# A change to a kernel

A Trainium2 kernel in raw Bass. Each change is traced through the code before it is run; then its result is given, and at the end why.

## The inputs

From the reference program:

~~~python
kernel_name = 'mk_perceiver_d2_seqx_r8_e969d4'
~~~

The reference program's inputs, by name, type and shape:

~~~text
x: float32 [16, 64, 256]
ctx_512: float32 [16, 128, 64]
L0_xattn_Wq: float32 [2048, 256]
L0_xattn_w_kc_q: float32 [16, 128, 192]
L0_xattn_w_kc_kv: float32 [16, 128, 64]
L0_xattn_W_qr: float32 [16, 192, 64]
L0_xattn_W_kr: float32 [16, 64, 64]
L0_xattn_Wo: float32 [256, 2048]
L0_attn_Wq: float32 [256, 256]
L0_attn_Wk: float32 [256, 256]
L0_attn_Wv: float32 [256, 256]
L0_attn_Wo: float32 [256, 256]
L0_ffn_SU_ug: float32 [256]
L0_ffn_SU_dp: float32 [1024]
L0_ffn_Wscale_ug: float32 [2048]
L0_ffn_Wscale_dp: float32 [256]
L0_ffn_W_up: float32 [1024, 256]
L0_ffn_W_gate: float32 [1024, 256]
L0_ffn_W_down: float32 [256, 1024]
L1_xattn_Wq: float32 [256, 256]
L1_xattn_Wkv_expand: float32 [512, 64]
L1_xattn_Wout: float32 [256, 256]
L1_attn_W_qkv: float32 [8192, 256]
L1_attn_W_z: float32 [4096, 256]
L1_attn_W_a: float32 [32, 256]
L1_attn_W_b: float32 [32, 256]
L1_attn_conv_w: float32 [8192, 4]
L1_attn_A_log: float32 [32]
L1_attn_dt_bias: float32 [32]
L1_attn_norm_w: float32 [128]
L1_attn_W_out: float32 [256, 4096]
L1_ffn_gate_w: float32 [32, 256]
L1_ffn_Wg: float32 [32, 96, 256]
L1_ffn_Wu: float32 [32, 96, 256]
L1_ffn_Wd: float32 [32, 256, 96]
~~~

## The kernel

This version passes the check below. Parts that the changes do not touch are left out, as marked.

~~~python
import numpy as np
import concourse.bass as bass
from concourse import mybir
from contextlib import ExitStack
F32 = mybir.dt.float32
ALU = mybir.AluOpType
ACT = mybir.ActivationFunctionType
AX = mybir.AxisListType
P = 128
B, S, D = 16, 64, 256
TILES = B * S // P
DC = D // P
L, DCTX = 128, 64
# ... lines 14 to 26 left out
def shape_constants():
# ... lines 28 to 34 left out
    def rope(length, dim):
        inv = (np.float32(1.0) / np.float32(10000.0) ** (np.arange(0, dim, 2, dtype=np.float32) / np.float32(dim))).astype(np.float32)
        f = np.arange(length, dtype=np.float32)[:, None] * inv[None, :]
        return np.repeat(np.sin(f), 2, axis=-1), np.repeat(np.cos(f), 2, axis=-1)
# ... lines 39 to 54 left out
    sq, cq = rope(S, CQ)
# ... lines 56 to 60 left out
    sk, ck = rope(L, DCTX)
    sk = sk * np.where(np.arange(DCTX) < DCTX // 2, -1.0, 1.0)
# ... lines 63 to 68 left out
def build(nc, d, out):
    root = ExitStack()
    with root:
# ... lines 72 to 93 left out
        kvT = sb(root, "kvT", [2 * DCTX, B, L])
        W2 = sb(root, "W2", [P, H0 // 2, D])
        yA = kvT[:, :, :].rearrange("p b l -> p (b l)").rearrange("p (c n) -> p c n", c=4)
        flow = W2[:, :, :].rearrange("p g n -> p (g n)").rearrange("p (k f n) -> p k f n", k=2, f=2)
        acc, th = flow[:, 0, :, :], flow[:, 1, :, :]
        PS = root.enter_context(nc.psum_tensor("PS", [P, 8, 512], F32))
# ... lines 100 to 108 left out
        kvr = sb(mid, "kvr", [P, B, DCTX])
        ctT = sb(mid, "ctT", [DCTX, TILES, 2, S])
        TTd = nc.dram_tensor("queries_scratch", (DCTX, B, H0, S), F32, kind="Internal").ap()
        weights = (aw, xw, xkv, ug, dn, wsd, su, sud) = tuple(
            sb(mid, name, shape) for name, shape in
            (("aw", [P, DC, 4 * D]), ("xw", [P, DC, 2 * D]), ("xkv", [DCTX, 2 * D]), ("ug", [P, DC, 2 * INTER]), ("dn", [P, IC, D]),
             ("wsd", [P, D]), ("su", [P, DC]), ("sud", [P, IC])))
        q = {n: nc.alloc_semaphore("queries_" + n) for n in ("st1", "tl0", "tl1", "tl2", "tl3")}
        phase1(nc, d, sb, semaphores, C, over, X, HT, PS, con, carrier, bn, mv, ve, rstd, hn, kvr, kvT, ctT, TTd, W2, weights, early, b1, q)
        phase2(nc, d, sb, semaphores, C, over, each, X, HT, PS, carrier, bn, mv, ve, rstd, hn, kvr, kvT, ctT, TTd, W2, weights, early, yA, acc, th, b1, q)
# ... lines 119 to 122 left out
def phase1(nc, d, sb, semaphores, C, over, X, HT, PS, con, carrier, bn, mv, ve, rstd, hn, kvr, kvT, ctT, TTd, W2, weights, early, b1, q):
    KW = D + CQ + DCTX + D
    RW = CQ + DCTX
    TILE_BANK = (2, 3, 2, 3, 5, 6, 5, 6)
    with ExitStack() as ctx:
        aw, xw, xkv, ug, dn, wsd, su, sud = weights
        cxT, cxr = (b1[:, k, :].rearrange("p (b l) -> p b l", l=L) for k in range(2))
        cx, cr = (b1[:, 2, k * 1024:(k + 1) * 1024].rearrange("p (b c) -> p b c", c=DCTX) for k in range(2))
        wsu = b1[:, 3, :]
        wk = sb(ctx, "wk", [P, 2, KW])
        wr = sb(ctx, "wr", [P, 2, RW])
        cw = sb(ctx, "cw", [P, 2, DC, 3 * P])
        mw = sb(ctx, "mw", [P, 2, 3, DCTX])
        ra = sb(ctx, "ra", [P, 2, 512])
        rb = sb(ctx, "rb", [P, 2, 512])
        rc = sb(ctx, "rc", [P, 2, 512])
        rd = sb(ctx, "rd", [P, 2, 512])
        re = sb(ctx, "re", [P, 2, 512])
        rf = sb(ctx, "rf", [P, 2, 512])
        sw = sb(ctx, "sw", [P, 2, 512])
        rot = sb(ctx, "rot", [P, 2, 3, 512])
        tts = sb(ctx, "tts", [P, 2, 512])
        s = semaphores(ctx, "xa xb cons ctx ctt w0 w1 ug next kv kvd stats norm root turned hT cf wf cs ms ws "
                            "q0 q1 sw0 sw1 prod0 prod1 last0 last1 rope0 rope1 t0 t1 ts0 ts1 st0 dnw prep ugd", "p1_")
        PAIRS0 = H0 // 2
        def qbank(f, t):
            return 2 + 3 * f + t
        def view(ap):
            return ap.rearrange("p (b s) -> p b s", s=S)
        with nc.Block() as block:
            @block.sync
            def _(sp):
                def load(h):
                    if h > 1:
                        sp.wait_ge(s["wf"], h // 2)
                    sp.dma_start(wk[:, h % 2, :], d["l0x_k"][h:h + 1, :, :].rearrange("a p n -> (a p) n")).then_inc(s[f"w{h % 2}"], 16)
                    sp.dma_start(wr[64 * (h % 2):64 * (h % 2) + R0, h // 2 % 2, :], d["l0x_r"][h:h + 1, :, :].rearrange("a p n -> (a p) n")).then_inc(s[f"w{h % 2}"], 16)
                def store(u, f):
                    sp.wait_ge(s[f"ts{f}"], u + 1)
                    for c in range(2):
                        b = f * 8 + c * 4
                        sp.dma_start(TTd[:, b:b + 4, 2 * u:2 * u + 2, :].rearrange("p b h s -> p b (h s)"),
                                     tts[64 * c:64 * c + DCTX, f, :].rearrange("p (b n) -> p b n", b=4)).then_inc(s["st0"] if f == 0 else q["st1"], 16)
                def load_queries():
                    sp.wait_ge(s["st0"], PAIRS0 * 32)
                    sp.wait_ge(s["kv"], 2)
                    sp.wait_ge(s["prep"], 7)
                    sp.wait_ge(s["ugd"], DC)
                    for t in range(4):
                        for r in range(2):
                            sp.dma_start(b1[64 * r:64 * r + DCTX, t, :].rearrange("p (b n) -> p b n", b=2)[:, :, 0:512],
                                         TTd[:, 2 * t:2 * t + 2, 8 * r:8 * r + 8, :].rearrange("p b h s -> p b (h s)")).then_inc(q[f"tl{t}"], 16)
                def ahead(u):
                    if u == 0:
                        sp.dma_start(dn[:, :, :], d["ffn_dn"]).then_inc(s["dnw"], 16)
                        sp.dma_start(wsd[:, :], d["ffn_wsd"].partition_broadcast(P)).then_inc(s["dnw"], 16)
                    if u == 1:
                        sp.dma_start(wsu[:, :], d["ffn_ws"].partition_broadcast(P)).then_inc(s["ug"], 16)
                        sp.dma_start(su[:, :], d["ffn_su"]).then_inc(s["next"], 16)
                        sp.dma_start(sud[:, :], d["ffn_sud"]).then_inc(s["dnw"], 16)
                    if u == 2:
                        sp.dma_start(ug[:, :, :], d["ffn_ug"]).then_inc(s["ug"], 16)
# ... lines 185 to 191 left out
                        first = d["gdn_w"][0:1, :, :].rearrange("a p n -> (a p) n")
                        sp.dma_start(wab[:, :, :], d["gdn_ab"]).then_inc(s["next"], 16)
                        sp.dma_start(al[:, :], d["gdn_al"].partition_broadcast(P)).then_inc(s["next"], 16)
                        sp.dma_start(dtb[:, :], d["gdn_dt"].partition_broadcast(P)).then_inc(s["next"], 16)
                        sp.dma_start(nw[:, :], d["gdn_nw"]).then_inc(s["next"], 16)
                        for h in range(2):
                            sp.dma_start(taps0[:, h, :], d["gdn_w"][h:h + 1, :, 8 * D:].rearrange("a p n -> (a p) n")).then_inc(s["next"], 16)
                        for at, w in ((0, kq0[:, :]), (2 * D, v0[:, :]), (4 * D, z0[:, :]), (6 * D, out0[:, :, :].rearrange("p c n -> p (c n)"))):
                            sp.dma_start(w, first[:, at:at + 2 * D]).then_inc(s["next"], 16)
                half = TILES // 2
                x = d["x"].rearrange("(n b) s c -> (b s) n c", b=2)
                sp.dma_start(X[:, 0:half, :], x[:, 0:half, :]).then_inc(s["xa"], 16)
                sp.dma_start(con[:, :], d["consts"]).then_inc(s["cons"], 16)
                sp.dma_start(X[:, half:TILES, :], x[:, half:TILES, :]).then_inc(s["xb"], 16)
                load(0)
                load(1)
                for r in (slice(0, DCTX), slice(DCTX, 2 * DCTX)):
                    sp.dma_start(cxT[r, :, :], d["ctxT"]).then_inc(s["ctx"], 16)
                    sp.dma_start(cxr[r, :, :], d["ctxT_rolled"]).then_inc(s["ctx"], 16)
                sp.dma_start(cx[:, :, :], d["ctx"]).then_inc(s["ctx"], 16)
                sp.dma_start(cr[:, :, :], d["ctx_rolled"]).then_inc(s["ctx"], 16)
                sp.dma_start(ctT[:, :, :, :].rearrange("p t b s -> p (t b) s"), d["ctxT"][:, :, 0:S]).then_inc(s["ctt"], 16)
                load(2)
                load(3)
                for u in range(PAIRS0):
                    ahead(u)
                    store(u, 0)
                    if u + 2 < PAIRS0:
                        load(2 * u + 4)
                        load(2 * u + 5)
                    if u == PAIRS0 - 1:
                        sp.wait_ge(s["ctt"], 16)
                        sp.wait_ge(s["next"], 14 * 16)
                        load_queries()
                    store(u, 1)
            @block.tensor
            def _(pe):
                def turn(t):
                    pe.wait_ge(s["norm"], t + 1)
                    if t >= 2 and t % 4 >= 2:
                        pe.wait_ge(s["hT"], t - 1)
                    for c in range(DC):
                        mm = pe.transpose(PS[:, TILE_BANK[t], c * P:(c + 1) * P], hn[:, t % 4, c * P:(c + 1) * P], C("ident"))
                    mm.then_inc(s["turned"], 1)
                def fold(h):
                    p = h % 2
                    pe.wait_ge(s[f"w{p}"], (h // 2) * 32 + 32)
                    if h > 0:
                        pe.wait_ge(s["cs"], h)
                    for c in range(DC):
                        mm = pe.matmul(PS[:, 0, c * CQ:(c + 1) * CQ], wk[:, p, c * P:(c + 1) * P],
                                       wk[:, p, D:D + CQ], start=True, stop=True)
                    mm.then_inc(s["cf"], 1)
                def fold_pair(u):
                    if u > 0:
                        pe.wait_ge(s["ws"], u)
                    for t in range(3):
                        for r in range(2):
                            rows = slice(64 * r, 64 * r + R0)
                            mm = pe.matmul(PS[rows, 1, t * DCTX:(t + 1) * DCTX], wr[rows, u % 2, t * 64:(t + 1) * 64], wr[rows, u % 2, CQ:RW],
                                           start=True, stop=True)
                    for r in range(2):
                        mm = pe.matmul(PS[64 * r:64 * r + DCTX, 1, D:2 * D], wk[:, r, D + CQ:D + CQ + DCTX],
                                       wk[:, r, D + CQ + DCTX:KW], start=True, stop=True)
                    mm.then_inc(s["wf"], 1)
                def queries(u, f):
                    if f == 0:
# ... lines 259 to 267 stand in the diff
                    mm.then_inc(s[f"q{f}"], 1)
                def keys(u, f):
                    if f == 0:
                        pe.wait_ge(s["ms"], u + 1)
                    pe.wait_ge(s[f"rope{f}"], u * 3 + 3)
                    for t in range(3):
                        for c in range(2):
                            for r in range(2):
                                rows = slice(64 * r, 64 * r + 64)
                                mm = pe.matmul(PS[64 * c:64 * c + DCTX, qbank(f, r), 0:256], mw[rows, u % 2, t, :],
                                               rot[rows, f, t, c * 256:(c + 1) * 256], start=(t == 0), stop=(t == 2))
                    mm.then_inc(s[f"t{f}"], 1)
                pe.wait_ge(s["cons"], 16)
                for t in range(4):
                    turn(t)
                fold(0)
                fold(1)
                fold_pair(0)
                for u in range(PAIRS0):
                    queries(u, 0)
# ... lines 288 to 301 stand in the diff
                    a.wait_ge(s["turned"], t + 1)
                    a.activation(HT[:, :, t * P:(t + 1) * P], PS[:, TILE_BANK[t], 0:D].rearrange("p (c n) -> p c n", c=DC),
                                 ACT.Copy).then_inc(s["hT"], 1)
                def folded(h):
                    u, p = h // 2, h % 2
# ... lines 307 to 316 stand in the diff
                        a.wait_ge(s[f"rope{f}"], u * 3)
                    x = PS[:, qbank(f, 2), :]
                    for to, of in ((0, 32), (32, 0), (64, 96), (96, 64)):
                        y = a.activation(sw[to:to + 32, f, :], x[of:of + 32, :], ACT.Copy)
                    y.then_inc(s[f"sw{f}"], 1)
                def keep_keys(u, f):
                    a.wait_ge(s[f"t{f}"], u + 1)
                    if u > 0:
                        a.wait_ge((s["st0"], q["st1"])[f], u * 32)
                    a.activation(tts[:, f, :].rearrange("p (b r s) -> p r b s", b=4, r=2),
                                 PS[:, qbank(f, 0):qbank(f, 0) + 2, 0:256].rearrange("p r (b s) -> p r b s", b=4), ACT.Copy).then_inc(s[f"ts{f}"], 1)
                for t in range(4):
# ... lines 329 to 346 stand in the diff
                for t in range(TILES):
                    g.wait_ge(s["stats"], t * 3 + 3)
                    g.tensor_tensor(rstd[:, t % 4, :], ve[:, t % 4, :], C("mhalf")[:, 0:1], ALU.pow).then_inc(s["root"], 1)
                g.wait_ge(s["ug"], 32)
                for k in range(DC):
                    g.tensor_tensor(ug[:, k, :], ug[:, k, :], wsu[:, :], ALU.mult).then_inc(s["ugd"], 1)
                g.wait_ge(s["prep"], 7)
                g.tensor_tensor(dn[:, :, :], dn[:, :, :], over(wsd[:, :], IC), ALU.mult)
            @block.vector
            def _(v):
                def norm_stats(t):
                    p = t % 4
                    v.bn_stats(bn[:, p, :], X[:, t, :]).then_inc(s["stats"], 1)
                    v.wait_ge(s["stats"], t * 3 + 1)
                    v.memset(carrier[:, :], 0.0)
                    v.bn_aggr(mv[:, p, :], bn[:, p, :]).then_inc(s["stats"], 1)
                    v.wait_ge(s["stats"], t * 3 + 2)
                    v.tensor_scalar(ve[:, p, :], mv[:, p, 1:2], 1e-5, None, ALU.add).then_inc(s["stats"], 1)
                def norm_apply(t):
                    p = t % 4
                    if t >= 4:
                        v.wait_ge(s["turned"], t - 3)
                    v.wait_ge(s["root"], t + 1)
                    v.tensor_scalar(hn[:, p, :], X[:, t, :], mv[:, p, 0:1], rstd[:, p, :],
# ... lines 371 to 373 left out
                def rope(u, f):
                    a, b, c = (view(PS[:, qbank(f, t), :]) for t in range(3))
                    prod, done = s[f"prod{f}"], s[f"rope{f}"]
                    v.wait_ge(s[f"q{f}"], u + 1)
                    if u > 0:
                        v.wait_ge(s[f"t{f}"], u)
                    v.tensor_tensor(view(ra[:, f, :]), a, table("cosq", 0), ALU.mult).then_inc(prod, 1)
                    v.tensor_tensor(view(rb[:, f, :]), b, table("sinq", 0), ALU.mult).then_inc(prod, 1)
                    v.tensor_tensor(view(rc[:, f, :]), b, table("cosq", 1), ALU.mult).then_inc(prod, 1)
                    v.tensor_tensor(view(rd[:, f, :]), a, table("sinq", 1), ALU.mult).then_inc(prod, 1)
                    v.wait_ge(prod, u * 4 + 2)
                    v.tensor_tensor(rot[:, f, 0, :], ra[:, f, :], rb[:, f, :], ALU.subtract).then_inc(done, 1)
                    v.wait_ge(prod, u * 4 + 4)
                    v.tensor_tensor(rot[:, f, 1, :], rc[:, f, :], rd[:, f, :], ALU.add).then_inc(done, 1)
                    v.wait_ge(s[f"sw{f}"], u + 1)
                    v.tensor_tensor(view(re[:, f, :]), c, table("cosq", 2), ALU.mult).then_inc(s[f"last{f}"], 1)
                    v.tensor_tensor(view(rf[:, f, :]), view(sw[:, f, :]), table("sinq", 2), ALU.mult).then_inc(s[f"last{f}"], 1)
                    v.wait_ge(s[f"last{f}"], u * 2 + 2)
                    v.tensor_tensor(rot[:, f, 2, :], re[:, f, :], rf[:, f, :], ALU.add).then_inc(done, 1)
# ... lines 393 to 405 left out
                    if k == 5:
                        v.wait_ge(s["kvd"], 4)
                        v.tensor_tensor(kvr[:, :, :], kvr[:, :, :], cr[:, :, :], ALU.add).then_inc(s["kv"], 1)
                def butterfly(k):
                    flat = dn[:, :, :].rearrange("p c n -> p (c n)")
                    src, dst = ((flat, b1[:, 0, :]), (b1[:, 0, :], b1[:, 1, :]), (b1[:, 1, :], flat))[k]
                    a0 = src.rearrange("p (g two n) -> p g two n", two=2, n=D << k)
                    o0 = dst.rearrange("p (g two n) -> p g two n", two=2, n=D << k)
                    if k == 0:
                        v.wait_ge(s["dnw"], 48)
                        v.tensor_scalar(sud[:, :], sud[:, :], INTER ** -0.5 / 2, None, ALU.mult).then_inc(s["prep"], 1)
                        v.wait_ge(s["kv"], 1)
                    else:
                        v.wait_ge(s["prep"], 1 + 2 * k)
                    v.tensor_tensor(o0[:, :, 0, :], a0[:, :, 0, :], a0[:, :, 1, :], ALU.add).then_inc(s["prep"], 1)
                    v.tensor_tensor(o0[:, :, 1, :], a0[:, :, 0, :], a0[:, :, 1, :], ALU.subtract).then_inc(s["prep"], 1)
                v.wait_ge(s["xa"], 16)
                for t in range(TILES):
                    if t == TILES // 2:
                        v.wait_ge(s["xb"], 16)
                    norm_stats(t)
                    if t > 0:
                        norm_apply(t - 1)
                norm_apply(TILES - 1)
# ... lines 430 to 438 stand in the diff
    SLOTS = 4
    PER_SLOT = ("tt sc sm ex nr nn tp pt cx ct qk vm q vv kb av ot "
                "out res stats root turned hT fh fhs ug th fy")
    with ExitStack() as ctx:
        aw, xw, xkv, ug, dn, wsd, su, sud = weights
        b2 = sb(ctx, "b2", [P, SLOTS, 2048])
        hT = sb(ctx, "hT", [P, SLOTS, DC, P])
        qT = sb(ctx, "qT", [P, SLOTS, DC, P])
        oT = sb(ctx, "oT", [P, SLOTS, DC, P])
        vb = sb(ctx, "vb", [P, SLOTS, 2 * PAIRS, 2, HD])
        mx = sb(ctx, "mx", [P, SLOTS, 16])
        rs = sb(ctx, "rs", [P, SLOTS, 16])
        s = semaphores(ctx, "f_pe f_act vzero w_pj w_tap w_conv w_th w_y "
                       + " ".join(f"{n}{p}" for n in PER_SLOT.split() for p in range(SLOTS)), "p2_")
        ctx.callback(lambda: nc.clear_and_free_semaphores(list(q.values())))
        def at(t):
            return t % SLOTS, t // SLOTS
        def queries(p, b):
            return b1[:, p, b * 1024:b * 1024 + 512].rearrange("p (g n) -> p g n", n=P)
        def probs_x(p, b):
            return b2[:, p, b * 1024:(b + 1) * 1024].rearrange("p (g l) -> p g l", l=L)
        def probs_xT(p, b):
            return b1[:, p, b * 1024:(b + 1) * 1024].rearrange("p (g h s) -> p g h s", h=2, s=S)
        def ctxT(p):
            return b2[:, p, 0:1024].rearrange("p (g n) -> p g n", n=P)
        def keys(p):
            return b1[:, p, 0:1024].rearrange("p (q h s) -> p q h s", q=4, s=S)
# ... lines 466 to 479 left out
        with nc.Block() as block:
            @block.sync
            def _(sp):
                def load(t):
# ... lines 484 to 487 left out
                    for r in range(2):
                        sp.dma_start(b1[64 * r:64 * r + DCTX, p, :].rearrange("p (b n) -> p b n", b=2)[:, :, 0:512],
# ... lines 490 to 492 left out
            def _(pe):
# ... lines 494 to 497 left out
                def score_x(t, b):
# ... lines 499 to 510 left out
                    for g in range(H0 // 4):
                        for r in range(2):
                            rows = slice(64 * r, 64 * r + DCTX)
# ... lines 514 to 526 left out
                def context(t):
                    p, n = at(t)
                    pe.wait_ge(s[f"pt{p}"], n * 4 + 2)
                    for b in range(2):
                        for h in range(2):
                            mm = pe.matmul(PS[64 * h:64 * h + DCTX, 2 * p + b, :], kvr[:, 2 * t + b, :], probs_xT(p, b)[:, :, h, :],
                                           start=True, stop=True)
                        mm.then_inc(s[f"cx{p}"], 1)
                def out_x(t):
                    p, n = at(t)
                    pe.wait_ge(s[f"ct{p}"], n * 2 + 2)
                    for g in range(H0 // 2):
                        mm = pe.matmul(PS[:, 2 * p, 0:D], ctxT(p)[:, g, :], W2[:, g, :], start=(g == 0), stop=(g == H0 // 2 - 1))
# ... lines 540 to 569 left out
                def scores(t, a):
# ... lines 571 to 573 left out
                    for c in range(DC):
                        for b in range(2):
                            for r in range(2):
                                rows = slice(64 * r, 64 * r + 64)
                                mm = pe.matmul(PS[64 * b:64 * b + S, 2 * p + r, c * 256:(c + 1) * 256], qT[rows, p, c, b * S:(b + 1) * S],
                                               keys(p)[rows, 2 * c + b, :, :].rearrange("p h s -> p (h s)"), start=True, stop=True)
# ... lines 580 to 677 left out
            def _(a):
                def keep_fold():
                    a.wait_ge(s["f_pe"], 1)
                    for m in range(IC):
                        y = a.activation(dn[:, m, :], PS[:, 4 + m // 2, m % 2 * D:(m % 2 + 1) * D], ACT.Copy, scale=sud[:, m:m + 1])
# ... lines 683 to 687 left out
                def keep_x(t, b):
                    p, n = at(t)
                    a.wait_ge(s[f"tp{p}"], n * 4 + b + 1)
                    a.activation(b1[:, p, b * 1024:(b + 1) * 1024], both(p), ACT.Copy).then_inc(s[f"pt{p}"], 1)
                def keep_context(t):
                    p, n = at(t)
                    for b in range(2):
                        a.wait_ge(s[f"cx{p}"], n * 2 + b + 1)
                        a.activation(ctxT(p)[:, :, b * S:(b + 1) * S], bank(p, b).rearrange("p (g s) -> p g s", s=S),
                                     ACT.Copy).then_inc(s[f"ct{p}"], 1)
                def keep_hT(t, q):
# ... lines 699 to 701 left out
                    if q == 1:
                        for c in range(DC):
                            y = a.activation(hT[:, p, c, :], x[:, c * P:(c + 1) * P], ACT.Copy, scale=su[:, c:c + 1])
                        y.then_inc(s[f"hT{p}"], 1)
                    elif q == 3:
                        a.activation(HT[:, :, t * P:(t + 1) * P], chunks(x[:, 0:D]), ACT.Copy).then_inc(s[f"hT{p}"], 1)
                    else:
                        a.activation(hT[:, p, :, :], chunks(x[:, 0:D]), ACT.Copy).then_inc(s[f"hT{p}"], 1)
                def keep_qv(t, k):
                    p, n = at(t)
                    a.wait_ge(s[f"qk{p}"], n * 2 + k + 1)
                    a.activation(qT[:, p, :, :], chunks(bank(p, 0)[:, 0:D]), ACT.Copy).then_inc(s[f"q{p}"], 1)
                    a.wait_ge(s[f"vm{p}"], n * 2 + k + 1)
                    for b in range(2):
                        for h in range(2):
                            a.activation(vb[64 * h:64 * h + S, p, b * PAIRS:(b + 1) * PAIRS, h, :],
                                         PS[64 * b:64 * b + S, 2 * p + 1, 0:D].rearrange("p (g h d) -> p g h d", h=2, d=HD)[:, :, h, :],
                                         ACT.Copy).then_inc(s[f"vv{p}"], 1)
# ... lines 720 to 723 left out
                def keep_p(t, k):
                    p, n = at(t)
                    a.wait_ge(s[f"tp{p}"], n * 4 + k + 3)
                    a.activation(b2[:, p, 1024:2048], both(p), ACT.Copy).then_inc(s[f"pt{p}"], 1)
                def keep_o(t, k):
                    p, n = at(t)
                    a.wait_ge(s[f"av{p}"], n * 2 + k + 1)
                    a.activation(oT[:, p, :, :], chunks(bank(p, 0)[:, 0:D]), ACT.Copy).then_inc(s[f"ot{p}"], 1)
                def w_tap(k):
# ... lines 733 to 735 left out
                    a.activation(acc[:, k % 2, :], PS[:, k % 2, :], ACT.Copy, scale=wc[:, 0, 4 * k + 3:4 * k + 4]).then_inc(s["w_tap"], 1)
# ... lines 737 to 739 left out
                def keep_hadamard(t):
                    p, n = at(t)
                    a.wait_ge(s[f"fh{p}"], n + 1)
                    a.activation(qT[:, p, :, :], chunks(bank(p, 1)[:, 0:D]), ACT.Copy, scale=D ** -0.5).then_inc(s[f"fhs{p}"], 1)
# ... lines 744 to 801 left out
            def _(v):
# ... lines 803 to 839 left out
                def key_blocks(t, a):
# ... lines 841 to 843 left out
                    v.tensor_tensor(keys(p), x.unsqueeze(2).broadcast_to([P, 4, 4, S]),
# ... lines 845 to 907 left out
def phase3(nc, d, sb, semaphores, C, over, each, X, HT, PS, carrier, early, yA, acc, th, bn, mv, ve, rstd, hn, wg0):
    TK = B * S
    with ExitStack() as ctx:
# ... lines 911 to 950 left out
        ms = sb(ctx, "ms", [P, 2, TILES])
        s = semaphores(ctx, "ab_mm ab_v ab_a ab_p ab_b ab_g ab_r win vin zin cin oin nin nws pj tap conv th y zz zt z2 u16 qq kk dg nr nm rr gj gm dps e ed et av pd "
                            "d1 sin sub d3 t16 x xs yy tu mt zs ct mss o us ms gz fz og0 og1 ogt ogs wo xa todd wof vt vc zero sx gin nst nrt nap", "p3_")
# ... lines 954 to 991 left out
        with nc.Block() as block:
# ... lines 993 to 1078 left out
            def _(pe):
# ... lines 1080 to 1169 left out
                def cross(j):
                    pe.wait_ge(s["t16"], j * 64 + 64)
                    if j + 1 < HK:
                        pe.wait_ge(s["e"], j * 2 + 4)
                    else:
                        pe.wait_ge(s["xa"], j * 2 - 2)
                    for n in range(TILES):
                        for b in range(2):
                            for hv in range(2):
                                r, w = slice(64 * b, 64 * b + S), place(hv, b)
                                mm = pe.matmul(PS[w:w + S, 6 + hv, n * 2 * SUB:(n + 1) * 2 * SUB], AT[r, j % 2, hv, n, :],
                                               left(T[r, :, :, :])[:, hv * TILES + n, :, :], start=True, stop=True)
                    mm.then_inc(s["x"], 1)
                def grow(j):
                    pe.wait_ge(s["xs"], j * 3 + 2)
                    pe.wait_ge(s["u16"], j * 128 + 128)
                    for n in range(TILES):
                        for b in range(2):
                            for hv in range(2):
                                r, w = slice(64 * b, 64 * b + S), place(hv, b)
                                mm = pe.matmul(PS[r, 6 + hv, 256 + n * 2 * SUB:256 + (n + 1) * 2 * SUB], TT16[w:w + S, hv, n, :],
                                               Xs[w:w + S, hv * TILES + n, :], start=True, stop=True)
                    mm.then_inc(s["yy"], 1)
# ... lines 1193 to 1251 left out
                    if m == 0:
                        pe.wait_ge(s["ogs"], g * 2 + 2)
                        pe.wait_ge(s["wof"], g + 1)
                        if g + 2 < HK:
                            pe.wait_ge(s["av"], g * 2 + 6)
                            pe.wait_ge(s["pd"], g * 2 + 6)
                    if m == 2 and g < LAST:
                        pe.wait_ge(s["gz"], g * 2 + 3)
                    if m == 2 and g == LAST:
                        pe.wait_ge(s["xa"], g * 2)
                    for w in range(2):
                        n = 2 * m + w
                        for hv in range(2):
                            mm = pe.matmul(PS[:, wbank(m), w * D:(w + 1) * D], ogT[:, hv, n * P:(n + 1) * P], wo[:, hv, :],
                                           start=(hv == 0), stop=(hv == 1))
                    if m % 2:
                        mm.then_inc(s["wo"], 1)
                def step(j):
                    h, g = j + 1, j - 1
                    project(h, 0)
                    project(h, 1)
                    turn_v(j, 1)
                    decay_sums(h)
# ... lines 1275 to 1285 stand in the diff
                    mix(j)
                    project_z(j, 0)
                    correct(j)
                    project(h, 7)
                    outs(j)
                    project_z(j, 1)
                    project_z(j, 2)
                    project_z(j, 3)
                    for m in range(4):
                        project_out(g, m)
                    turn_v(h, 0)
                def project_ab():
                    n = TILES - 1
                    for k in range(DC):
                        mm = pe.matmul(PS[:, 5, n * 2 * HV:(n + 1) * 2 * HV], HT[:, k, n * P:(n + 1) * P], wab[:, k, :],
                                       start=(k == 0), stop=(k == DC - 1))
                    mm.then_inc(s["ab_mm"], 1)
                project_ab()
                project(0, 1)
                project(0, 3)
                project(0, 5)
                decay_sums(0)
                scores(0)
                project(0, 6)
# ... lines 1310 to 1313 left out
                def first():
# ... lines 1315 to 1323 left out
                    cross(0)
                    scores(1)
                    grow(0)
# ... lines 1327 to 1334 left out
                def last():
# ... lines 1336 to 1341 left out
                    cross(j)
                    project_z(j, 2)
                    grow(j)
# ... lines 1345 to 1362 left out
            def _(a):
                def tap(h, q):
# ... lines 1365 to 1369 left out
                    a.activation(acc[:, flows(h, q), :], PS[:, qbank(h, q), :], ACT.Copy, scale=wc[:, h % 2, 4 * c + 3:4 * c + 4]).then_inc(s["tap"], 1)
# ... lines 1371 to 1384 left out
                def keep_X(j):
                    a.wait_ge(s["x"], j * 2 + 1)
                    for c in range(2):
                        a.activation(Xs[:, :, c * SUB:(c + 1) * SUB].rearrange("p (h n) s -> p h n s", h=2),
                                     PS[:, 6:8, 0:256].rearrange("p h (n c s) -> p h n c s", c=2, s=SUB)[:, :, :, c, :], ACT.Copy,
                                     scale=C("rows")[:, c:c + 1]).then_inc(s["xs"], 1)
                def keep_lower(j):
                    a.wait_ge(s["x"], j * 2 + 2)
                    a.activation(flat2(Xs[:, :, :]).rearrange("p (h n) -> p h n", h=2), PS[:, 6:8, 0:256], ACT.Copy, scale=C("rows")[:, 2:3]).then_inc(s["xs"], 1)
                def keep_Z(j):
                    a.wait_ge(s["mt"], j * 2 + 2)
                    a.activation(matrices(Zs[:, :, :, :]), wide(4).rearrange("p (m s) -> p m s", s=S)[:, :, 2 * SUB:S],
                                 ACT.Copy).then_inc(s["zs"], 1)
                def square_o(j, hv):
                    a.wait_ge(s["o"], j * 2 + hv + 1)
                    if j > 0:
                        a.wait_ge(s["ms"], j * 4 - 3 + hv)
                    a.activation(so[:, hv, :], wide(obank(hv)), ACT.Square).then_inc(s["us"], 1)
                def keep_v(h, hv):
# ... lines 1404 to 1406 left out
                    if hv == 0:
                        a.activation(flat(V[:, 0, :, :]), wide(2), ACT.Copy).then_inc(s["vc"], 1)
                    else:
                        a.activation(flat(V[64:P, 1, :, :]), wide(2)[0:64, :], ACT.Copy)
                        a.activation(flat(V[0:64, 1, :, :]), wide(2)[64:P, :], ACT.Copy).then_inc(s["vc"], 1)
                def swap_scale(h):
                    a.wait_ge(s["rr"], h * 7 + 5)
                    if h > 1:
                        a.wait_ge(s["mss"], h * 2 - 2)
                    a.activation(skx[64:P, h % 2, :], sk[0:64, h % 2, :], ACT.Copy)
                    a.activation(skx[0:64, h % 2, :], sk[64:P, h % 2, :], ACT.Copy).then_inc(s["sx"], 1)
                def scale_wo(g):
                    a.wait_ge(s["oin"], g * 16 + 16)
                    a.activation(wo[:, :, :], wo[:, :, :], ACT.Copy, scale=nw[:, :]).then_inc(s["wof"], 1)
                def keep_out(g, hv):
                    a.wait_ge(s["ogt"], g * 2 + hv + 1)
                    if g > 0:
                        a.wait_ge(s["wo"], g * 2)
                    a.activation(ogT[:, hv, :], wide(4 if hv == 0 else 2), ACT.Copy).then_inc(s["ogs"], 1)
                def step(j):
                    h, g = j + 1, j - 1
                    tap(h, 0)
                    tap(h, 1)
                    keep_v(j, 1)
                    tanh(h, 0)
                    tanh(h, 1)
                    tap(h, 2)
                    decays(h)
# ... lines 1435 to 1444 stand in the diff
                    keep_lower(j)
                    keep_Z(j)
                    tanh(h, 5)
                    tanh_z(j, 0)
                    tap(h, 7)
                    scale_wo(g)
                    tanh_z(j, 1)
                    square_o(j, 0)
                    tanh_z(j, 2)
                    square_o(j, 1)
                    tanh(h, 6)
                    tanh_z(j, 3)
                    swap_scale(h)
                    tanh(h, 7)
                    keep_v(h, 0)
                a.wait_ge(s["ab_v"], 2)
                a.activation(eb, bv, ACT.Exp).then_inc(s["ab_a"], 1)
                a.activation(al[:, :], al[:, :], ACT.Exp).then_inc(s["ab_a"], 1)
                tap(0, 1)
                a.activation(ea, av, ACT.Abs).then_inc(s["ab_a"], 1)
                a.wait_ge(s["ab_a"], 3)
                a.activation(ea, ea, ACT.Exp, scale=-1.0).then_inc(s["ab_a"], 1)
                a.wait_ge(s["ab_a"], 4)
                a.activation(ea, ea, ACT.Ln, bias=1.0).then_inc(s["ab_a"], 1)
# ... lines 1469 to 1475 left out
                a.activation(nw[:, :], nw[:, :], ACT.Copy, scale=DK ** -0.5 / 4).then_inc(s["nws"], 1)
# ... lines 1477 to 1485 left out
                def first():
# ... lines 1487 to 1499 left out
                    keep_X(0)
# ... lines 1501 to 1513 left out
                def last():
# ... lines 1515 to 1521 left out
                    keep_X(j)
# ... lines 1523 to 1535 left out
            def _(g):
# ... lines 1537 to 1589 left out
                def gates(j):
                    g.wait_ge(s["ms"], j * 4 + 4)
                    g.tensor_tensor(ms[:, :, :].rearrange("p h n -> p (h n)"), ms[:, :, :].rearrange("p h n -> p (h n)"),
                                    C("mhalf")[:, 0:2 * TILES], ALU.pow).then_inc(s["fz"], 1)
                    g.wait_ge(s["fz"], j * 2 + 1)
                    g.tensor_tensor(ms[:, :, :], ms[:, :, :], over(rr[:, j % 2, TILES:2 * TILES], 2), ALU.mult).then_inc(s["fz"], 1)
                    g.wait_ge(s["fz"], j * 2 + 2)
                    for hv in range(2 if j < LAST else 1):
                        g.wait_ge(s["gz"], j * 2 + 2 - hv)
                        g.tensor_tensor(dl[:, hv, :, :], dl[:, hv, :, :], each(ms[:, hv, :], DK), ALU.mult).then_inc(s[f"og{hv}"], 1)
# ... lines 1600 to 1639 left out
            def _(v):
# ... lines 1641 to 1688 left out
                def update(j):
                    v.wait_ge(s["yy"], j + 1)
                    t = T[:, :, :, :].rearrange("p h n (a c s) -> p h n a c s", a=2, c=2)[:, :, :, :, 0, :].rearrange("p h n a s -> p h (n a) s")
                    v.tensor_tensor(t, t, PS[:, 6:8, 256:512].rearrange("p h (m s) -> p h m s", s=SUB), ALU.subtract).then_inc(s["tu"], 1)
# ... lines 1693 to 1702 left out
                def sum_o(j, hv):
                    v.wait_ge(s["us"], j * 2 + hv + 1)
                    if hv == 0 and j > 0:
                        v.wait_ge(s["fz"], j * 2)
                        v.wait_ge(s["og1"], j)
                    v.tensor_reduce(ms[:, hv, :], so[:, hv, :].rearrange("p (n c) -> p n c", c=DK), AX.X, ALU.add).then_inc(s["ms"], 1)
                def gate(j, hv):
                    v.wait_ge(s["us"], j * 2 + hv + 1)
                    v.wait_ge(s["z2"], j * 4 + 4)
                    v.tensor_tensor(dl[:, hv, :, :], wide(obank(hv)).rearrange("p (n c) -> p n c", c=DK),
                                    z2[:, :, hv, :], ALU.mult).then_inc(s["gz"], 1)
                def level(j):
                    v.wait_ge(s["ms"], j * 4 + 2)
                    v.tensor_tensor(ms[:, :, :], ms[:, :, :], over(r2[:, j % 2, TILES:2 * TILES], 2), ALU.mult).then_inc(s["ms"], 1)
                    v.wait_ge(s["ms"], j * 4 + 3)
                    v.tensor_scalar(ms[:, :, :], ms[:, :, :], 1.0 / (4 * DK * DK), 1e-6, ALU.mult, ALU.add).then_inc(s["ms"], 1)
                def step(j):
                    h, g = j + 1, j - 1
                    conv(h, 0)
                    conv(h, 1)
                    silu(h, 0)
                    silu(h, 1)
                    conv(h, 2)
                    conv(h, 3)
# ... lines 1727 to 1734 stand in the diff
                    make_A(h, 0)
                    make_A(h, 1)
                    for hv in range(2):
                        keep_M(j, hv)
                    silu(h, 5)
                    silu_z(j, 0)
                    conv(h, 7)
                    make_P(h, 0)
                    make_P(h, 1)
                    silu_z(j, 1)
                    sum_o(j, 0)
                    silu_z(j, 2)
                    silu_z(j, 3)
                    gate(j, 1)
                    sum_o(j, 1)
                    level(j)
                    silu(h, 6)
                    if g >= 0:
                        residual(g, 0)
                        residual(g, 1)
                    silu(h, 7)
                    gate(j, 0)
                ps = PS[:, 5, :].rearrange("p (n h) -> p n h", n=TILES)
                v.wait_ge(s["ab_mm"], 1)
# ... lines 1759 to 1779 left out
                def first():
# ... lines 1781 to 1792 left out
                    update(0)
# ... lines 1794 to 1811 left out
                def last():
# ... lines 1813 to 1815 left out
                    update(j)
# ... lines 1817 to 1828 left out
                    v.tensor_tensor(dl[:, 1, :, :], dl[:, 1, :, :], each(ms[:, 1, :], DK), ALU.mult).then_inc(s["og1"], 1)
# ... lines 1830 to 1854 left out
def phase4(nc, d, sb, semaphores, C, over, each, X, HT, PS, carrier, bn, mv, ve, rstd, hn, wg0, out):
# ... lines 1856 to 1861 left out
    with ExitStack() as ctx:
        wr = sb(ctx, "w_router", [P, DC, NE])
# ... lines 1864 to 1885 left out
        with nc.Block() as block:
            @block.sync
            def _(sp):
                o = out.rearrange("(n b) s c -> (b s) n c", b=2)
                def store(a, b):
                    sp.wait_ge(s["res"], b)
                    sp.dma_start(o[:, a:b, :], X[:, a:b, :]).then_inc(s["stored"], 16)
# ... lines 1893 to 1899 left out
                store(0, HALF)
                store(HALF, HALF + 2)
                store(HALF + 2, TILES)
# ... lines 1903 to 1987 left out
            def _(a):
                def keep_hT(f, t, k):
                    n = f * HALF + t
                    a.wait_ge(s["turned"], k + 1 if f == 0 else HALF + k // 2 * 2 + 2)
                    a.activation(HT[:, :, n * P:(n + 1) * P], turned(f, t).rearrange("p (c n) -> p c n", c=DC), ACT.Copy).then_inc(s["hT"], 1)
# ... lines 1993 to 1995 left out
                def keep_weights(f):
                    a.wait_ge(s["wt"], f + 1)
                    a.activation(WB[:, f, :].rearrange("p (t n) -> p t n", t=HALF), weights(f), ACT.Copy, scale=0.5).then_inc(s["wb"], 1)
# ... lines 1999 to 2106 left out
def layouts(i):
# ... lines 2108 to 2112 left out
    rolled = np.concatenate([ctx[..., DCTX // 2:], ctx[..., :DCTX // 2]], axis=-1)
# ... lines 2114 to 2166 left out
~~~

## The check

Each version is built for the chip and then run in the instruction-level simulator with its race detector on. The run must end, and the outputs must be finite and agree with the reference within bounds. A version can fail by a data race, a semaphore race, a deadlock, NaN or inf, wrong values, a read of memory that it has not written, or a refusal by the build. The simulator fills memory that was never written with NaN and refuses most reads of bytes that still belong to an earlier tile.

## Change 1, to the kernel above

~~~diff
--- before.py
+++ after.py
@@ -259,9 +259,9 @@
                         pe.wait_ge(s["cs"], u * 2 + 2)
                     if u == 0:
                         pe.wait_ge(s["hT"], 4 * f + 4)
-                    else:
-                        pe.wait_ge(s[f"ts{f}"], u)
-                    for t in range(3):
+                    for t in (2, 0, 1):
+                        if u > 0 and t == 0:
+                            pe.wait_ge(s[f"ts{f}"], u)
                         for k in range(DC):
                             mm = pe.matmul(PS[:, qbank(f, t), :], cw[:, u % 2, k, t * P:(t + 1) * P],
                                            HT[:, k, f * 512:(f + 1) * 512], start=(k == 0), stop=(k == DC - 1))
@@ -288,14 +288,16 @@
                     if u == 0:
                         for t in range(4, 8):
                             turn(t)
+                    if u + 1 < PAIRS0:
+                        fold(2 * u + 2)
+                        fold_pair(u + 1)
+                    if u > 0:
+                        keys(u - 1, 1)
                     queries(u, 1)
                     if u + 1 < PAIRS0:
-                        fold(2 * u + 2)
+                        fold(2 * u + 3)
                     keys(u, 0)
-                    if u + 1 < PAIRS0:
-                        fold(2 * u + 3)
-                        fold_pair(u + 1)
-                    keys(u, 1)
+                keys(PAIRS0 - 1, 1)
             @block.scalar
             def _(a):
                 def keep_hT(t):
@@ -307,10 +309,10 @@
                     a.wait_ge(s["cf"], h + 1)
                     a.activation(cw[:, u % 2, :, :].rearrange("p k (t r n) -> p k t r n", t=3, r=2)[:, :, :, p, :],
                                  PS[:, 0, 0:DC * CQ].rearrange("p (k t n) -> p k t n", k=DC, t=3), ACT.Copy).then_inc(s["cs"], 1)
-                    if p == 1:
-                        a.wait_ge(s["wf"], u + 1)
-                        a.activation(mw[:, u % 2, :, :], PS[:, 1, 0:3 * DCTX].rearrange("p (t n) -> p t n", t=3), ACT.Copy).then_inc(s["ms"], 1)
-                        a.activation(W2[:, u, :], PS[:, 1, D:2 * D], ACT.Copy).then_inc(s["ws"], 1)
+                def folded_pair(u):
+                    a.wait_ge(s["wf"], u + 1)
+                    a.activation(mw[:, u % 2, :, :], PS[:, 1, 0:3 * DCTX].rearrange("p (t n) -> p t n", t=3), ACT.Copy).then_inc(s["ms"], 1)
+                    a.activation(W2[:, u, :], PS[:, 1, D:2 * D], ACT.Copy).then_inc(s["ws"], 1)
                 def swap(u, f):
                     a.wait_ge(s[f"q{f}"], u + 1)
                     if u > 0:
@@ -329,18 +331,23 @@
                     keep_hT(t)
                 folded(0)
                 folded(1)
+                folded_pair(0)
                 for u in range(PAIRS0):
                     if u == 0:
                         for t in range(4, 8):
                             keep_hT(t)
                     swap(u, 0)
+                    if u + 1 < PAIRS0:
+                        folded(2 * u + 2)
+                    if u > 0:
+                        keep_keys(u - 1, 1)
+                    if u + 1 < PAIRS0:
+                        folded_pair(u + 1)
                     swap(u, 1)
                     if u + 1 < PAIRS0:
-                        folded(2 * u + 2)
+                        folded(2 * u + 3)
                     keep_keys(u, 0)
-                    if u + 1 < PAIRS0:
-                        folded(2 * u + 3)
-                    keep_keys(u, 1)
+                keep_keys(PAIRS0 - 1, 1)
             @block.gpsimd
             def _(g):
                 g.wait_ge(s["cons"], 16)
@@ -430,9 +437,9 @@
                 v.wait_ge(s["cons"], 16)
                 for u in range(PAIRS0):
                     rope(u, 0)
-                    rope(u, 1)
                     if 1 <= u <= 6:
                         latent(u - 1)
+                    rope(u, 1)
                     if 4 <= u <= 6:
                         butterfly(u - 4)
 def phase2(nc, d, sb, semaphores, C, over, each, X, HT, PS, carrier, bn, mv, ve, rstd, hn, kvr, kvT, ctT, TTd, W2, weights, early, yA, acc, th, b1, q):
@@ -1275,11 +1282,11 @@
                     project(h, 2)
                     project(h, 3)
                     turn_out(g, 0)
+                    cross(j)
                     turn_out(g, 1)
                     project(h, 4)
-                    cross(j)
+                    grow(j)
                     scores(h)
-                    grow(j)
                     project(h, 5)
                     project(h, 6)
                     lower_cross(j)
@@ -1435,10 +1442,10 @@
                     tap(h, 3)
                     keep_out(g, 0)
                     tanh(h, 2)
+                    keep_X(j)
                     tanh(h, 3)
                     tap(h, 4)
                     keep_out(g, 1)
-                    keep_X(j)
                     tanh(h, 4)
                     tap(h, 5)
                     tap(h, 6)
@@ -1727,8 +1734,8 @@
                     silu(h, 2)
                     silu(h, 3)
                     conv(h, 4)
+                    update(j)
                     norms(h)
-                    update(j)
                     silu(h, 4)
                     conv(h, 5)
                     conv(h, 6)
~~~

### Trace

1. The hunks, in order.
   - PE `queries`: the order of t becomes (2, 0, 1), and the `ts{f}` wait moves to just before t == 0. Banks 2 to 7.
   - PE loop: `fold(2u+2)` and `fold_pair(u+1)` move before `queries(u, 1)`. `keys(u-1, 1)` is deferred into the next trip. `fold(2u+3)` now follows `queries(u, 1)`. Buffers wk, wr, banks 0 and 1, semaphores w0, w1, wf, cf, t1.
   - ACT: `folded` loses its pair part, which becomes `folded_pair(u)`. Buffers mw, W2, semaphores ms, ws.
   - ACT loop: the same rotation, with a final `keep_keys(PAIRS0 - 1, 1)`.
   - DVE loop: `latent(u - 1)` now comes before `rope(u, 1)`.
   - Phase 3 PE: `cross(j)` and `grow(j)` are earlier. Banks 6 and 7, semaphores x, yy.
   - Phase 3 ACT: `keep_X(j)` is earlier. Phase 3 DVE: `update(j)` comes before `norms(h)`.

2. Does `queries` overwrite bank `qbank(f, 2)` too early, now that t == 2 runs ahead of `ts{f}`?
   - For f = 0, u = 1 this is bank 4. Its readers are `swap(0, 0)` and the `c` operand in `rope(0, 0)`.
   - PE has already run `keys(0, 0)`, which waits `rope0 >= 3`. The third rope0 increment follows `v.wait_ge(s["last0"], 2)`, and the `rf` product follows `v.wait_ge(s["sw0"], 1)`, so both reads have finished.
   - For f = 1, u = 1, `keys(0, 1)` sits just before `queries(1, 1)` and waits `rope1 >= 3`. Bank 7 is closed the same way.
   - Banks 2, 3 and 5, 6 (t = 0, 1) hold the keys outputs. `keep_keys` reads them before raising `ts{f}`, and the moved wait covers that.

3. Is mw or cw overwritten too early?
   - `folded_pair(u+1)` writes `mw[:, (u+1) % 2]`, last read by `keys(u-1, 1)`. On ACT, `keep_keys(u-1, 1)` comes first and waits `t1 >= u`. This closes.
   - `folded(2u+2)` writes `cw[:, (u+1) % 2]`, last read by `queries(u-1, 1)`. `swap(u-1, 1)` waited `q1 >= u` earlier on ACT. This closes.

4. What does `fold_pair(u+1)` read, and what orders those bytes?
   - It reads `wr[rows, u % 2, ...]` for r = 0 and 1, and `wk[:, r, D + CQ:...]` for r = 0 and 1. That is both heads of the pair.
   - Its only own wait is `pe.wait_ge(s["ws"], u)`, which says nothing about a DMA.
   - Weight arrival is waited for in `fold(h)`: `pe.wait_ge(s[f"w{p}"], (h // 2) * 32 + 32)`, p = h % 2. Formerly `fold(2u+2)` and `fold(2u+3)` both preceded the pair fold, so both w0 and w1 were covered.

5. First trips by hand on PE.
   - Before the loop: `fold(0)` waits w0 >= 32, `fold(1)` waits w1 >= 32, `fold_pair(0)` reads heads 0 and 1. This is covered.
   - u = 0: `queries(0, 0)`, `turn(4..7)`, `fold(2)` with w0 >= 64, then `fold_pair(1)` with ws >= 1. It reads `wk[:, 1, ...]` and `wr[64:64+R0, 1, ...]` as head 3.
   - Head 3 is written by `load(3)` on SP, whose two DMAs take w1 from 32 to 64. The greatest w1 value PE has waited for is 32.
   - `fold(3)`, which waits w1 >= 64, now comes later, after `queries(0, 1)`.

6. Could another chain order `load(3)` before `fold_pair(1)`?
   - `load(3)` is issued right behind `load(2)` on SP, and `fold(2)` waited for load(2)'s w0. The Trainium skill's DMA page states that completion is not FIFO per issuing engine and that only the semaphore's full count shows landing. Load(2) having landed therefore says nothing of load(3).
   - The other PE waits up to that point are cons, whose DMA SP issues before `load(3)`, and hT, cs, norm and ws. The last four come from ACT and DVE work on HT, cw, hn and W2. None of the printed code outside `fold` waits on w1. SP does not wait on w1 either.
   - So the write of head 3's bytes and the PE read are unordered. For `wr[64.., 1, :]` it is also the first write of that slot.

7. A middle trip, u = 3: `fold(8)` waits w0 >= 160, then `fold_pair(4)` reads head 9 in `wk[:, 1]`. `fold(7)` waited only w1 >= 128, while head 9 needs 160. The same gap recurs. On the last trip the `u + 1 < PAIRS0` guard is false, so there is no pair fold. The last exposed trip is u = PAIRS0 - 2.

8. Does the reverse hazard also open, with `load(2u+5)` overwriting `wk[:, 1]` before `fold(2u+3)` has read it?
   - The wait `wf >= u + 2` in `load` no longer implies that `fold(2u+3)` is done, since `fold_pair(u+1)` raises it sooner.
   - SP, however, runs `store(u, 0)` first, which waits `ts0 >= u + 1`. That comes from `keep_keys(u, 0)` after `t0 >= u + 1`, raised by `keys(u, 0)`, which stands behind `fold(2u+3)` on PE. Matmuls complete in program order, so the overwrite is ordered.

9. Deadlock in the rotation?
   - `store(u, 1)` waits for `keep_keys(u, 1)`, now in trip u+1, which needs `fold(2u+4)` and `fold_pair(u+2)` first. SP issues `load(2u+4)` and `load(2u+5)` before `store(u, 1)`, waiting wf >= u+2, which trip u supplies.
   - `fold(2u+4)` waits `cs >= 2u+4`, given by `folded(2u+3)` in ACT's trip u. No cycle shows. On the last trip `load_queries` needs st0, kv, prep and ugd, none of which depends on `store(u, 1)`. The body of `latent` is left out.

10. Phase 3. `grow(j)` waits `xs >= 3j+2`, from the moved `keep_X(j)`, which waits `x >= 2j+1`, from the moved `cross(j)`. `update(j)` waits `yy >= j+1`. In each pair the producer's move keeps it reachable. Which banks `turn_out` and `project` use, and what `norms` touches, is left out, so nothing further is claimed here.

11. Weighing. The unordered pair of step 6 exists on every schedule: the DMA of head 2u+3 into `wk[:, 1]` and `wr[64.., :]` against PE's reads in `fold_pair(u+1)`. It is first met at u = 0 in phase 1, ahead of everything in phase 3. If the DMA were late, the first use of `wr` slot 1 could be a read of unwritten memory, but that depends on timing, whereas the missing order does not. The race detector is expected to report a data race between the weight load and the pair fold.

Verdict before the run: it fails with a data race (chance of passing: 4 in 100).

### Result

The version failed with a data race.

~~~text
RaceCondition: Single-core race (core 0)
READ(wr) without proper synchronization with prior op WRITE(wr) that updates p1_w1 to 64, but this READ only waited on p1_w1 >= 32. The prior op is SDMA packets on HWDGE queue of SP (qSPDynamicHW) engines 0,1,2,3,4,5,6,7,8,9,10,11,12,13,14,15 (#17 on engine 0).
Prior Instruction I-71 :  SP DMACopy out=[dt.float32@wr_set+33024:[[512, 64], [1, 256]]] in=[dt.float32@in_l0x_r_set+49152:[[256, 64], [1, 256]]] queue=qSPDynamicHW mode=Copy oob_is_err=True cce_op=AluOpType.bypass single_packet=False ant_dge_precooked=False  update:S[p1_w1]+=16
Current Instruction I-249 :  PE Matmult out=[dt.float32@PS_set+262656:[[4096, 64], [1, 64]]] in=[dt.float32@wr_set+33216:[[512, 64], [1, 64]], dt.float32@wr_set+33024:[[512, 64], [1, 64]]] start_tensor_calc=True stop_tensor_calc=True tile_size=(64, 64) tile_position=(64, 64) 
~~~

## Trying a fix

Steps 4 to 6 found it. I-71 is `load(3)` writing `wr`, raising `p1_w1` to 64; I-249 is `fold_pair(1)` at r = 1, covered only to 32. Pair u must wait `w1 >= u * 32 + 32` itself; `fold(2u)` already covers w0.

~~~diff
--- before.py
+++ after.py
@@ -244,4 +244,5 @@
                     mm.then_inc(s["cf"], 1)
                 def fold_pair(u):
+                    pe.wait_ge(s["w1"], u * 32 + 32)
                     if u > 0:
                         pe.wait_ge(s["ws"], u)
~~~

Head 2u+1 brings w1 to exactly u * 32 + 32, so both `wk[:, 1]` and `wr[64.., :]` are covered. SP issues that load before `store(u - 1, 1)`, and it needs only `wf >= u`, already raised, so no cycle appears. The next w1 increment follows this pair's wf, hence the new wait. The main risk is a hidden fault in phase 3 or in `latent`, whose banks and waits are partly left out. Chance of passing: 80 in 100.

The patched version passed the check.

The run confirms that a w1 wait in `fold_pair` cures the fault; the patched version was not run on a chip. All reorderings stay. A late odd-head load now also holds `keys(u - 1, 1)` and `queries(u, 1)`, the overlap given up. The forecast's "needs only `wf >= u`" is too narrow: for u >= 2, `load(2u+1)` also stands behind `store(u - 2, 0)`, which waits `ts0 >= u - 1`, and for u >= 3 behind `store(u - 3, 1)`, which waits `ts1 >= u - 2`. The `keys` calls that feed both stores stand ahead of `fold_pair(u)` on PE, so these waits add no cycle in the printed lines; part of `ahead` and of `latent` is left out. Phase 3 passed but was not tested alone.

## Why change 1 failed

Before change 1, `fold(2 * u + 3)` stood ahead of `fold_pair(u + 1)`, and its w1 wait protected the pair fold's reads. The message shows the missing wait. The rule is on the Trainium skill's DMA page: only the full completion count shows landing, and completion is not FIFO per issuing engine. A chip could therefore also read bytes from before the load (not run).

The trace in hindsight. The forecast was right. Steps 4 to 6 decided it. Step 8's chain through `store(u, 0)` holds in the failing version, and the patched version keeps it and still relies on it.

Steps 9 and 10 rested partly on left-out lines (`latent`, `turn_out`, `project`, `norms`). The patch leaves those reorderings alone, so the patched version settles the doubts for the check only.

To carry over. When a helper that reads two loads is moved ahead of one of the helpers that waited for them, recount every load semaphore it inherited against its own reads; a later load on the same queue is not covered by an earlier load's completion.
